# A change to a kernel

A Trainium2 kernel in raw Bass. Each change is traced through the code before it is run; then its result is given, and at the end why.

## The inputs

From the reference program:

~~~python
kernel_name = 'mk_gnn_resnorm_d1_gnn_r8_f1b6d4'
~~~

The reference program's inputs, by name, type and shape:

~~~text
x: float32 [6250, 128]
src: int32 [200000]
dst: int32 [200000]
L0_gnn_Wq: float32 [2, 128, 128]
L0_gnn_bq: float32 [2, 128]
L0_gnn_Wk: float32 [2, 128, 128]
L0_gnn_bk: float32 [2, 128]
L0_gnn_Wv: float32 [2, 128, 128]
L0_gnn_bv: float32 [2, 128]
L0_gnn_Wo: float32 [2, 128, 128]
L0_gnn_bo: float32 [2, 128]
L0_gnn_Wpos: float32 [2, 128, 128]
L0_gnn_bpos: float32 [2, 128]
L0_gnn_Wdeg: float32 [2, 1, 128]
L0_gnn_bdeg: float32 [2, 128]
L0_gnn_ln1_g: float32 [2, 128]
L0_gnn_ln1_b: float32 [2, 128]
L0_gnn_ln2_g: float32 [2, 128]
L0_gnn_ln2_b: float32 [2, 128]
L0_gnn_W1: float32 [2, 128, 512]
L0_gnn_b1: float32 [2, 512]
L0_gnn_W2: float32 [2, 512, 128]
L0_gnn_b2: float32 [2, 128]
~~~

## The kernel

This version passes the check below. Parts that the changes do not touch are left out, as marked.

~~~python
from contextlib import ExitStack
import concourse.bass as bass
from concourse import mybir
ALU = mybir.AluOpType
ACT = mybir.ActivationFunctionType
AX_X = mybir.AxisListType.X
F32 = mybir.dt.float32
I32 = mybir.dt.int32
BF16 = mybir.dt.bfloat16
U8 = mybir.dt.uint8
P = 128
N, D, H, L, FF, E = 6250, 128, 8, 2, 512, 200000
HD = D // H
NT = -(-N // P)
NP = NT * P
LAST = N - (NT - 1) * P
T = 8
CH = T * P
NC = -(-E // CH)
EP = NC * CH
HALF = P // 2
NW = (N - 1) // HALF + 1
QROWS = (NW - 1) * HALF + P
MW = D + H
FC = FF // P
QKV = 3 * D
FAR = 1 << 14
OUTSIDE = 255
LIMIT = 50.0
EPS = 1e-5
RING_KV = 4
WORK = 5
LAG = 1
EARLY = 2
CPT = -(-P * E // (N * CH))
HG = 32
HEAD_START = 8
OUT_TILES = 6
NEWTON = 3
RSQRT_MAGIC = float(0x5F3759DF)
class Counter:
    def __init__(self, sem):
        self.sem, self.value = sem, 0
class Lane:
    def __init__(self, done):
        self.done, self.queue, self.seen = done, [], {}
        self.before, self.regular, self.general = self.queue, [], []
    def done_point(self):
        return self.done, self.done.value
    def wait(self, *points):
        for counter, value in points:
            if self.seen.get(counter, 0) < value:
                self.seen[counter] = value
                self.queue.append(lambda e, s=counter.sem, v=value: e.wait_ge(s, v))
    def do(self, instruction, *args, after=(), **kw):
        self.wait(*after)
        self.done.value += 1
        self.queue.append(lambda e: instruction(*args, **kw).then_inc(self.done.sem, 1))
        return self.done, self.done.value
    def part(self, last, instruction, *args, after=(), **kw):
        if last:
            return self.do(instruction, *args, after=after, **kw)
        self.wait(*after)
        self.queue.append(lambda e: instruction(*args, **kw))
    def dma(self, counter, start, *args, after=(), **kw):
        self.wait(*after)
        counter.value += 16
        self.queue.append(lambda e: start(*args, **kw).then_inc(counter.sem, 16))
        return counter, counter.value
    def play(self, engine, irregular):
        for step in self.before:
            step(engine)
        is_irregular = engine.value_load(irregular, min_val=0, max_val=2 * NC)
        with engine.If(is_irregular == 0):
            for step in self.regular:
                step(engine)
        with engine.Else():
            for step in self.general:
                step(engine)
class Ring:
    def __init__(self, buffers):
        self.buffers, self.free, self.turn = buffers, [()] * len(buffers), 0
    def take(self):
        i = self.turn % len(self.buffers)
        self.turn += 1
        free, self.free[i] = self.free[i], None
        assert free is not None, "the buffer is still held"
        return i, self.buffers[i], free
def graph_transformer(nc, x, src, dst, Wq, bq, Wk, bk, Wv, bv, Wo, bo, Wpos, bpos, Wdeg, bdeg,
                      ln1_g, ln1_b, ln2_g, ln2_b, W1, b1, W2, b2, out):
    with ExitStack() as ctx:
        def sb(name, shape, dt=F32):
            return ctx.enter_context(nc.sbuf_tensor(name, shape, dt))
        def counter(name):
            return Counter(ctx.enter_context(nc.semaphore(name)))
        kv_table = [nc.dram_tensor(f"kv_table{l}", [NP, 2 * D], F32).ap() for l in range(L)]
        q_table = [nc.dram_tensor(f"q_table{l}", [QROWS, D], F32).ap() for l in range(L)]
        rel_table = nc.dram_tensor("rel_table", [EP], U8).ap()
        win_table = nc.dram_tensor("win_table", [NW, 2], I32).ap()
        x_all = sb("x_all", [P, NT, D])
        acc = sb("acc", [P, NW, MW])
        kv_ring = sb("kv_ring", [P, RING_KV, T, 2 * D])
        scratch = sb("scratch", [P, 5 * CH + 2 * T * MW])
# ... lines 104 to 109 left out
        att_clip = sb("att_clip", [P, T, H])
        work = sb("work", [P, WORK, 5 * P + QKV + MW + 32])
        w_qkv = sb("w_qkv", [P, L, QKV])
        b_qkv = sb("b_qkv", [P, L, QKV])
        w_pos = sb("w_pos", [P, L, D])
        w_o = sb("w_o", [P, L, D])
        w_1 = sb("w_1", [P, L, FF])
        w_2 = sb("w_2", [P, L, FC, D])
        w_deg = sb("w_deg", [NT, D])
        wz = sb("wz", [P, QKV])
        cols = sb("cols", [P, L, 8 + FC])
        rows = sb("rows", [1, L, 2, D])
# ... lines 122 to 133 left out
        any_base = sb("any_base", [P, 1])
        win_rows = sb("win_rows", [1, NW, 2], I32)
        iota_i = sb("iota_i", [P, P], I32)
        iota = sb("iota", [P, P])
# ... lines 138 to 140 left out
        window = sb("window", [1, NC], I32)
        deg_z = sb("deg_z", [P, NT])
        deg_zT = sb("deg_zT", [NT, P])
        n_bufs = 0
        def carve(size):
            nonlocal n_bufs
            n_bufs += size
            return scratch[:, n_bufs - size:n_bufs]
# ... lines 149 to 151 left out
        msg_ring = Ring([carve(T * MW).rearrange("p (t m) -> p t m", t=T) for _ in range(2)])
        accf = acc[:].rearrange("p w m -> p (w m)")
        in_acc = NW * MW // QKV
        def qkv_early(lo, hi):
            mem, first = (accf, 0) if lo < in_acc else (scratch, in_acc)
            return mem[:, (lo - first) * QKV:(hi - first) * QKV].rearrange("p (j n) -> p j n", n=QKV)
        spare = scratch[:, (NT - in_acc) * QKV:]
        src_lo = spare[:, 0:NC * T // 2].bitcast(BF16)
        stat = spare[:, NC * T // 2:NC * T // 2 + 14 * NT]
        deg_w = stat[:, 0:6 * NT]
        hist = kv_ring[:].rearrange("p a b c -> p (a b c)").bitcast(BF16)
        n_lo, n_hi = HALF * HG, NP // HALF * HG
        lo_ring = Ring([hist[:, i * n_lo:(i + 1) * n_lo].rearrange("p (v g) -> p v g", g=HG) for i in range(2)])
        hi_ring = Ring([hist[:, 2 * n_lo + i * n_hi:2 * n_lo + (i + 1) * n_hi].rearrange("p (v g) -> p v g", g=HG)
                        for i in range(2)])
        iota_rep = hist[:, 2 * (n_lo + n_hi):2 * n_lo + 3 * n_hi].rearrange("p (v g) -> p v g", g=HG)
        src_hi = hist[:, 2 * n_lo + 3 * n_hi:2 * n_lo + 3 * n_hi + NC * T]
        src_digits = [hist[:, 2 * i * NC * T:2 * (i + 1) * NC * T].bitcast(I32) for i in range(2)]
        by_chunk = sb("by_chunk", [1, 8, NC])
        first_i, last_i, base_i = (by_chunk[:, i, :].bitcast(I32) for i in range(3))
        base = by_chunk[:, 3, :]
        one_row = by_chunk[:, 4:8, :]
        psum = ctx.enter_context(nc.psum_tensor("psum", [P, 8, 512], F32))
        q_edge_ring = Ring([psum[:, 2 * i:2 * i + 2, :].rearrange("p b n -> p (b n)") for i in range(2)])
        sum_ring = Ring([psum[:, 4, 0:MW]])
        node_ring = Ring([psum[:, 5 + i, :] for i in range(3)])
        early_ring = Ring([psum[:, i, :] for i in range(5)])
        sp, pe, act, dve, pool = (Lane(counter(n)) for n in ("sp_done", "pe_done", "act_done", "dve_done", "pool_done"))
        c_const = counter("weights_in")
        c_x = counter("x_in")
        c_src, c_src_any = counter("src_in"), counter("src_in_any_order")
        c_dst, c_bounds = counter("dst_in"), counter("bounds_in")
        c_rel_out = counter("rel_out")
        c_q_out, c_kv_out = ([counter(f"{n}_out{i}") for i in range(WORK)] for n in ("q", "kv"))
        c_tables = [counter(f"first_tables_out{i}") for i in range(4)]
        c_zero = counter("zero_rows_out")
        c_win = counter("win_table_out")
        g_in, g_rows = counter("general_in"), counter("general_gathered")
        g_dve, g_pe, g_act = (counter(f"general_{n}") for n in ("dve", "pe", "act"))
        c_kv = [counter(f"gathered{i}") for i in range(RING_KV)]
        c_rel = [counter(f"rel_in{i}") for i in range(2)]
        c_qwin = [counter(f"q_win_in{i}") for i in range(2)]
        c_self = [counter(f"self_in{i}") for i in range(WORK)]
        c_xin = [counter(f"x_again{i}") for i in range(WORK)]
        c_out = [counter(f"out{i}") for i in range(WORK)]
        x_full = x[0:(NT - 1) * P, :].rearrange("(j p) f -> p j f", p=P)
        pad_x = dve.do(nc.vector.memset, x_all[:, NT - 1, :], 0.0)
        src_any_in = sp.dma(c_src_any, nc.sync.dma_start, src_idx[:], src.rearrange("(p k) -> p k", p=P))
        sp.dma(c_x, nc.sync.dma_start, x_all[:, 0:NT - 1, :], x_full)
        x_in = sp.dma(c_x, nc.sync.dma_start, x_all[0:LAST, NT - 1, :], x[(NT - 1) * P:N, :], after=[pad_x])
        def const(to, what):
            sp.dma(c_const, nc.sync.dma_start, to, what, allow_slow_non_contiguous=True)
        for l in range(L):
            for i, (W, b) in enumerate(((Wq, bq), (Wk, bk), (Wv, bv))):
                const(w_qkv[:, l, i * D:(i + 1) * D], W[l])
                const(b_qkv[:, l, i * D:(i + 1) * D], b[l].partition_broadcast(P))
            const(w_pos[:, l, :], Wpos[l])
            const(w_o[:, l, :], Wo[l])
            const(w_1[:, l, :], W1[l])
            const(w_2[:, l, :, :], W2[l].rearrange("(c p) n -> p c n", p=P))
            for i, v in enumerate((bpos, bdeg, ln1_g, ln1_b, ln2_g, ln2_b)):
                const(cols[:, l, i:i + 1], v[l].rearrange("(p a) -> p a", a=1))
            const(cols[:, l, 7:8], Wdeg[l, 0].rearrange("(p a) -> p a", a=1))
            const(cols[:, l, 8:8 + FC], b1[l].rearrange("(c p) -> p c", p=P))
            const(rows[0:1, l, 0, :], bo[l:l + 1, :])
            const(rows[0:1, l, 1, :], b2[l:l + 1, :])
        const(w_deg[:], Wdeg[1, 0].partition_broadcast(NT))
        weights_in = c_const, c_const.value
        chunks = dst.rearrange("(a c n) -> a c n", a=1, n=CH)
        act.dma(c_bounds, nc.scalar.dma_start, first_i[0:1, :].unsqueeze(2), chunks[:, :, 0:1],
                                             allow_slow_non_contiguous=True)
        act.dma(c_bounds, nc.scalar.dma_start, last_i[0:1, 0:NC - 1].unsqueeze(2), chunks[:, 0:NC - 1, CH - 1:CH],
                                             allow_slow_non_contiguous=True)
        act.dma(c_bounds, nc.scalar.dma_start, last_i[0:1, NC - 1:NC], dst[E - 1:E].rearrange("(a b) -> a b", a=1))
        bounds_in = c_bounds, c_bounds.value
        a = pool.do(nc.gpsimd.iota, iota_i[:], pattern=[[1, P]], base=0, channel_multiplier=0)
        iota_in = dve.do(nc.vector.tensor_copy, iota[:], iota_i[:], after=[a])
        rep_in = dve.do(nc.vector.tensor_copy, iota_rep, iota_i[:, 0:NP // HALF].unsqueeze(2).to_broadcast([P, NP // HALF, HG]), after=[a])
        a = pool.do(nc.gpsimd.memset, ones[:], 1.0)
        for t_, off in ((ident, 0), (down, -HALF), (up, HALF)):
            shapes_in = pool.do(nc.gpsimd.affine_select, out=t_[:], in_=ones[:], pattern=[[1, P]], compare_op=ALU.is_equal, fill=0.0, base=-off,
                channel_multiplier=-1, after=[a])
        part_p = dve.do(nc.vector.tensor_tensor, wz[:, 0:P], iota[:], ident[:], ALU.mult, after=[iota_in, shapes_in])
        part_in = dve.do(nc.vector.tensor_reduce, part[:], wz[:, 0:P], AX_X, ALU.add, after=[part_p])
        neg_part_in = dve.do(nc.vector.tensor_scalar, neg_part[:], part[:], -1.0, None, ALU.mult, after=[part_in])
        pool.do(nc.gpsimd.memset, small[:, 0:1], EPS)
        small_in = pool.do(nc.gpsimd.memset, small[:, 1:2], 1.5)
        zero_in = pool.do(nc.gpsimd.memset, zero_rows[:], 0.0)
        for l in range(L):
            zeros_out = act.dma(c_zero, nc.scalar.dma_start, q_table[l][NP:QROWS, :], zero_rows[:], after=[zero_in])
        a = pool.do(nc.gpsimd.iota, win_rows[:, :, 0], pattern=[[HALF, NW]], base=0, channel_multiplier=0)
        b = pool.do(nc.gpsimd.iota, win_rows[:, :, 1], pattern=[[1, NW]], base=0, channel_multiplier=0)
        win_out = act.dma(c_win, nc.scalar.dma_start, win_table.rearrange("(a w) b -> a w b", a=1), win_rows[:], after=[a, b])
        def ws(slot):
            w = work[:, slot, :]
            f = {"row": w[:, 0:P], "col": w[:, P:2 * P], "g": w[:, 2 * P:2 * P + 4 * P], "qkv": w[:, 5 * P:5 * P + QKV]}
            o = 5 * P + QKV
            return f, w[:, o:o + MW], w[:, o + MW:o + MW + 32]
        a = dve.do(nc.vector.tensor_scalar, src_digits[0], src_idx[:], HALF - 1, None, ALU.bitwise_and, after=[src_any_in])
# ... lines 251 to 253 left out
        dst_i = src_idx[:].rearrange("p (c t) -> p c t", t=T)
        dst_in = act.dma(c_dst, nc.scalar.dma_start, dst_i, dst.rearrange("(c p t) -> p c t", p=P, t=T), after=[digits_in])
        counts = psum[0:HALF, 6, 0:NP // HALF]
        n_steps = NC * T // HG
        def histogram():
            for s in range(n_steps):
                _, lo, lo_free = lo_ring.take()
                i, hi, hi_free = hi_ring.take()
                g = slice(s * HG, (s + 1) * HG)
                a = dve.do(nc.vector.tensor_tensor, lo, src_lo[:, g].unsqueeze(1).to_broadcast([P, HALF, HG]), iota_rep[:, 0:HALF, :], ALU.is_equal,
                    after=[digits_in, rep_in, *lo_free])
                a = dve.do(nc.vector.tensor_tensor, hi, src_hi[:, g].unsqueeze(1).to_broadcast([P, NP // HALF, HG]), iota_rep, ALU.is_equal,
                    after=[*hi_free])
                for k in range(HG):
                    b = pe.part(k == HG - 1, nc.tensor.matmul, counts, lo[:, :, k], hi[:, :, k],
                                start=s == 0 and k == 0, stop=s == n_steps - 1 and k == HG - 1, after=[a])
                lo_ring.free[i] = hi_ring.free[i] = [b]
                yield b
# ... lines 272 to 275 left out
        s2 = dve.do(nc.vector.tensor_scalar, b_qkv[:, :, 0:D], b_qkv[:, :, 0:D], HD ** -0.5, None, ALU.mult, after=[weights_in])
        weights_in = dve.do(nc.vector.tensor_tensor, cols[:, :, 6:7], cols[:, :, 0:1], cols[:, :, 1:2], ALU.add, after=[weights_in, s1, s2])
        a = dve.do(nc.vector.tensor_scalar, work[:, 0, 0:P], ones[:], cols[:, 0, 7:8], None, ALU.mult, after=[weights_in, shapes_in])
        wz_sum = pe.do(nc.tensor.matmul, psum[:, 7, 0:QKV], work[:, 0, 0:P], w_qkv[:, 0, :], start=True, stop=True, after=[a])
        def rsqrt(v, y, t, after):
            a = dve.do(nc.vector.tensor_scalar, t.bitcast(I32), v.bitcast(I32), 1, None, ALU.logical_shift_right, after=after)
            a = dve.do(nc.vector.tensor_scalar, y.bitcast(I32), t.bitcast(I32), -1.0, RSQRT_MAGIC, ALU.mult, ALU.add, after=[a])
            for _ in range(NEWTON):
                if v.shape[1] == 1:
                    a = dve.do(nc.vector.tensor_scalar, t, y, y, v, ALU.mult, ALU.mult, after=[a])
                else:
                    a = dve.do(nc.vector.tensor_tensor, t, y, y, ALU.mult, after=[a])
                    a = dve.do(nc.vector.tensor_tensor, t, t, v, ALU.mult, after=[a])
                a = dve.do(nc.vector.tensor_scalar, t, t, -0.5, 1.5, ALU.mult, ALU.add, after=[a])
                a = dve.do(nc.vector.tensor_tensor, y, y, t, ALU.mult, after=[a])
            return a
# ... lines 292 to 302 left out
        wz_in = dve.do(nc.vector.tensor_copy, wz[:], psum[:, 7, 0:QKV], after=[wz_sum])
        def chunk_windows():
# ... lines 305 to 337 left out
            return windows_in, steps_in, plan_in, rel_in, rel_out, src_in
        qkv_early_in = [None] * NT
        def transposed(xhat, ring, hT, after, g_col, b_col):
            i, ps, free = ring.take()
            a = pe.do(nc.tensor.transpose, ps[:, 0:P], xhat, ident[:], after=[*after, shapes_in, *free])
            yield
            a = act.do(nc.scalar.activation, hT, ps[:, 0:P], ACT.Identity, scale=g_col, bias=b_col, after=[a, weights_in])
            ring.free[i] = [a]
            yield a
        work_free = [[wz_in]] + [[] for _ in range(WORK - 1)]
        work_turn = [0]
        def take_work():
            s = work_turn[0] % WORK
            work_turn[0] += 1
            return s, work_free[s]
        def early(j):
            s, free = take_work()
            f, _, _ = ws(s)
            a = act.do(nc.scalar.activation, f["row"], x_all[:, j, :], ACT.Identity, scale=rstd0[:, j:j + 1], bias=shift0[:, j:j + 1],
                       after=[stats0, *free])
            yield
            for a in transposed(f["row"], early_ring, f["col"], [a], cols[:, 0, 2:3], cols[:, 0, 3:4]):
                yield
            i, ps, free = early_ring.take()
            pe.part(False, nc.tensor.matmul, ps[:, 0:P], w_pos[:, 0, :], f["col"], start=True, stop=False, after=[a, *free])
            a = pe.do(nc.tensor.matmul, ps[:, 0:P], ident[:], f["col"], start=False, stop=True)
            yield
            a = act.do(nc.scalar.activation, f["row"], ps[:, 0:P], ACT.Identity, bias=cols[:, 0, 6:7], after=[a])
            early_ring.free[i] = [a]
            yield
            i, ps, free = early_ring.take()
            a = pe.do(nc.tensor.matmul, ps[:, 0:QKV], f["row"], w_qkv[:, 0, :], start=True, stop=True, after=[a, *free])
            yield
            row = qkv_early(j, j + 1)[:, 0, :]
            a = act.do(nc.scalar.copy, row, ps[:, 0:QKV], after=[a])
            early_ring.free[i] = [a]
            work_free[s] = [a]
            qkv_early_in[j] = pool.do(nc.gpsimd.tensor_tensor, row, row, b_qkv[:, 0, :], ALU.add, after=[a])
        def pipeline(generators, width, between=None):
            waiting, active = list(generators), []
            while waiting or active:
                if waiting and len(active) < width:
                    active.append(waiting.pop(0))
                active = [g for g in active if next(g, True) is not True]
                if between is not None:
                    next(between, None)
        chunk_points = []
        def beside():
            for n, _ in enumerate(h_steps):
                if n == n_steps // 3:
                    chunk_points.extend(chunk_windows())
                yield
                yield
        pipeline([early(j) for j in range(NT)], WORK - 1, beside())
        windows_in, steps_in, plan_in, rel_in, rel_out, src_in = chunk_points
        for _ in h_steps:
            pass
        hist_done = (pe.done, pe.done.value)
        dw = [deg_w[:, i * NT:(i + 1) * NT] for i in range(5)]
        valid, deg, dev, sq, one = dw[0], dw[1], dw[2], dw[3], dw[4]
        a = pool.do(nc.gpsimd.affine_select, out=valid, in_=ones[:, 0:NT], pattern=[[-P, NT]], compare_op=ALU.is_ge,
                                              fill=0.0, base=N - 1, channel_multiplier=-1, after=[shapes_in, part_in])
        halves = stat[0:HALF, 12 * NT:14 * NT]
        b = dve.do(nc.vector.tensor_copy, halves, counts, after=[hist_done])
        halves = halves.rearrange("p (j h) -> p j h", h=2)
        pe.part(False, nc.tensor.matmul, psum[:, 7, 0:NT], ident[0:HALF, :], halves[:, :, 0], start=True, stop=False, after=[b])
        hist_done = pe.do(nc.tensor.matmul, psum[:, 7, 0:NT], up[0:HALF, :], halves[:, :, 1], start=False, stop=True)
        b = dve.do(nc.vector.scalar_tensor_tensor, out=deg, in0=psum[:, 7, 0:NT], scalar=1.0, in1=valid, op0=ALU.add, op1=ALU.mult, after=[a, hist_done, part_in])
        a = dve.do(nc.vector.tensor_reduce, one[:, 0:1], deg, AX_X, ALU.add, after=[b])
        total = psum[:, 7, 0:1]
        a = pe.do(nc.tensor.matmul, total, ones[:], one[:, 0:1], start=True, stop=True, after=[a])
        a = dve.do(nc.vector.tensor_scalar, one[:, 1:2], total, -1.0 / N, None, ALU.mult, after=[a])
        a = dve.do(nc.vector.scalar_tensor_tensor, out=dev, in0=deg, scalar=one[:, 1:2], in1=valid, op0=ALU.add, op1=ALU.mult, after=[a])
        a = dve.do(nc.vector.tensor_tensor, sq, dev, dev, ALU.mult, after=[a])
        a = dve.do(nc.vector.tensor_reduce, one[:, 2:3], sq, AX_X, ALU.add, after=[a])
        a = pe.do(nc.tensor.matmul, total, ones[:], one[:, 2:3], start=True, stop=True, after=[a])
        a = dve.do(nc.vector.tensor_scalar, one[:, 3:4], total, 1.0 / (N - 1), None, ALU.mult, after=[a])
        a = rsqrt(one[:, 3:4], one[:, 4:5], one[:, 5:6], [a])
        a = dve.do(nc.vector.tensor_scalar, one[:, 6:7], one[:, 4:5], one[:, 3:4], 1e-6, ALU.mult, ALU.add, after=[a])
        a = dve.do(nc.vector.reciprocal, one[:, 7:8], one[:, 6:7], after=[a])
        a = dve.do(nc.vector.tensor_scalar, deg_z[:], dev, one[:, 7:8], None, ALU.mult, after=[a])
        a = pe.do(nc.tensor.transpose, psum[0:NT, 7, 0:P], deg_z[:], ident[:], after=[a])
        deg_in = dve.do(nc.vector.tensor_copy, deg_zT[:], psum[0:NT, 7, 0:P], after=[a])
        node_ring.free = [[deg_in]] * 3
        def qkv_tile(l, j, s, xpT, after, ring):
            f, _, _ = ws(s)
            i, ps, free = ring.take()
            a = pe.do(nc.tensor.matmul, ps[:, 0:QKV], xpT, w_qkv[:, l, :], start=True, stop=True, after=[*after, *free])
            yield
            a = dve.do(nc.vector.tensor_tensor, f["qkv"], ps[:, 0:QKV], b_qkv[:, l, :], ALU.add, after=[a])
            ring.free[i] = [a]
            rows_ = slice(j * P, (j + 1) * P)
            kv = sp.dma(c_kv_out[s], nc.sync.dma_start, kv_table[l][rows_, :], f["qkv"][:, D:QKV], after=[a])
            q = sp.dma(c_q_out[s], nc.sync.dma_start, q_table[l][rows_, :], f["qkv"][:, 0:D])
            work_free[s] = [q, kv]
            kv_out[l].append(kv)
            q_out[l].append(q)
        q_out, kv_out = [[], []], [[], []]
        starts = [*range(0, in_acc, OUT_TILES), *range(in_acc, NT, OUT_TILES)]
        queues = (sp, nc.sync.dma_start), (act, nc.scalar.dma_start)
        for to, cols_, points, slots in ((kv_table[0], slice(D, QKV), kv_out[0], c_tables[0:2]), (q_table[0], slice(0, D), q_out[0], c_tables[2:4])):
            for n, (lo, hi) in enumerate(zip(starts, [*starts[1:], NT])):
                for j in range(lo, hi):
                    row = qkv_early(j, j + 1)[:, 0, cols_]
                    last = dve.do(nc.vector.scalar_tensor_tensor, out=row, in0=wz[:, cols_], scalar=deg_z[:, j:j + 1], in1=row,
                                  op0=ALU.mult, op1=ALU.add, after=[deg_in, wz_in, qkv_early_in[j]])
                lane, start = queues[n % 2]
                points.append(lane.dma(slots[n % 2], start, to[lo * P:hi * P, :].rearrange("(j p) n -> p j n", p=P),
                                       qkv_early(lo, hi)[:, :, cols_], after=[last]))
            points[:] = points[-2:]
        before_edges = [*q_out[0], *kv_out[0], last, rel_out, hist_done, plan_in, act.done_point()]
        acc_zero = dve.do(nc.vector.memset, accf, 0.0, after=before_edges)
        lanes = (sp, pe, act, dve, pool)
        for lane in lanes:
            lane.wait(plan_in, steps_in)
        early_free = [p for r in early_ring.free for p in r]
        scratch_free = before_edges
        counters = [v for v in (*[lane.done for lane in lanes], *c_q_out, *c_kv_out, *c_kv, *c_rel, *c_qwin, *c_self, *c_xin, *c_out)]
        snapshot = ([v.value for v in counters], [dict(lane.seen) for lane in lanes], [list(w) for w in work_free],
                    [list(f) for f in node_ring.free], work_turn[0])
        kv_free, rel_free, qwin_free, att_free = [], [], [], []
        prod_free, ok_free, acc_cleared = [], [], []
        acc_in, state = {}, {}
        def begin(queues):
            values, seen, free, node_free, turn = snapshot
            for v, value in zip(counters, values):
                v.value = value
            for lane, s_, queue in zip(lanes, seen, queues):
                lane.seen, lane.queue = dict(s_), queue
            for b in range(WORK):
                work_free[b] = list(free[b])
            work_turn[0] = turn
            node_ring.free = [list(f) for f in node_free]
            for r in (q_edge_ring, sum_ring, onehot_ring, onehotT_ring, msg_ring):
                r.free, r.turn = [early_free + scratch_free] * len(r.buffers), 0
            kv_free[:] = [[hist_done]] * RING_KV
            rel_free[:], qwin_free[:], att_free[:] = [[], []], [[], []], [[], []]
            prod_free[:], ok_free[:], acc_cleared[:] = scratch_free, [], []
            acc_in["last"] = acc_zero
            del q_out[1][:], kv_out[1][:]
            state.clear()
        def load_rel(c):
            b = c % 2
            r = sp.dma(c_rel[b], nc.sync.dma_start, rel_b[:, b, :], rel_table[c * CH:(c + 1) * CH].partition_broadcast(P),
                       after=[rel_out, *rel_free[b]])
            state[c] = {"rel": r}
        def load_queries(l, c):
            b = c % 2
            def q_load():
                w = nc.sync.value_load(window[0:1, c:c + 1], min_val=0, max_val=NW - 1)
                return nc.sync.dma_start(q_win[:, b, :], q_table[l][bass.ds(w * HALF, P), :])
            state[c]["q"] = sp.dma(c_qwin[b], q_load, after=[windows_in, zeros_out, *q_out[l], *qwin_free[b]])
        def gather(l, c):
            k = c % RING_KV
            pool.wait(src_in, *kv_out[l], *kv_free[k])
            for t in range(T):
                g = pool.dma(c_kv[k], nc.gpsimd.indirect_dma_start, kv_ring[:, k, t, :], None, kv_table[l],
                    bass.IndirectOffsetOnAxis(ap=src_idx[:, c * T + t:c * T + t + 1], axis=0))
            state.setdefault(("g", c), g)
            state[("g", c)] = g
        def exp_and_ln():
            act.queue.append(lambda e: e.preload_act_table_set("natural_log_exp_and_others"))
        def onehot(c):
            i, s_, free = onehot_ring.take()
            a = dve.do(nc.vector.tensor_tensor, s_, rel[:, c, :].unsqueeze(2).to_broadcast([P, T, P]), iota[:].unsqueeze(1).to_broadcast([P, T, P]),
                ALU.is_equal, after=[rel_in, iota_in, *free])
            state[c].update(S=s_, S_i=i, S_in=a)
        def onehotT(c):
            st = state[c]
            i, sT, free = onehotT_ring.take()
            a = act.do(nc.scalar.activation, sT, rel_b[:, c % 2, :], ACT.Abs, bias=neg_part[:], after=[st["rel"], neg_part_in, *free])
            rel_free[c % 2] = [a]
            a = act.do(nc.scalar.activation, sT, sT, ACT.Relu, bias=1.0, scale=-1.0, after=[a])
            st.update(ST=sT.rearrange("p (m t) -> p m t", t=T), ST_i=i, ST_in=a)
        def spread(c):
            st = state[c]
            i, ps, free = q_edge_ring.take()
            pe.wait(st["ST_in"], st["q"], *free)
            for t in range(T):
                a = pe.part(t == T - 1, nc.tensor.matmul, ps[:, t * P:(t + 1) * P], st["ST"][:, :, t], q_win[:, c % 2, :],
                            start=True, stop=True)
            onehotT_ring.free[st["ST_i"]] = [a]
            qwin_free[c % 2] = [a]
            st.update(qe=ps, qe_i=i, qe_in=a)
        def products(c):
            st = state[c]
            k = c % RING_KV
            a = dve.do(nc.vector.tensor_tensor, prod.rearrange("p (t d) -> p t d", t=T), st["qe"].rearrange("p (t d) -> p t d", t=T),
                                                 kv_ring[:, k, :, 0:D], ALU.mult,
                       after=[st["qe_in"], state[("g", c)], *prod_free])
            q_edge_ring.free[st["qe_i"]] = [a]
            st.update(prod_in=a)
        def scores(c):
            st = state[c]
            b = c % 2
            a = dve.do(nc.vector.tensor_reduce, att[:, b, :, :].rearrange("p t h -> p (t h)"),
                                                 prod.rearrange("p (g d) -> p g d", d=HD), AX_X, ALU.add,
                       after=[st["prod_in"], *att_free[b]])
            prod_free[:] = [a]
            d = dve.do(nc.vector.tensor_tensor, att_ok[:], att[:, b], att[:, b], ALU.is_equal, after=[a, *ok_free])
            a = dve.do(nc.vector.tensor_scalar, att_clip[:], att[:, b], -LIMIT, LIMIT, ALU.max, ALU.min, after=[a, *ok_free])
            a = dve.do(nc.vector.tensor_tensor, att[:, b], att_clip[:], att_ok[:], ALU.mult, after=[a, d])
            ok_free[:] = [a]
            st.update(att_in=a)
        def weights_of(c):
            st = state[c]
            b = c % 2
            mi, m_, free = msg_ring.take()
            a = act.do(nc.scalar.activation, m_[:, :, D:MW], att[:, b], ACT.Exp, after=[st["att_in"], *free])
            att_free[b] = [a]
            st.update(m=m_, m_i=mi, ex_in=a)
        def messages(c):
# ... lines 550 to 561 left out
            msg_ring.free[st["m_i"]] = [b]
            st.update(sum=ps, sum_i=i, sum_in=b)
        def accumulate(c):
            st = state.pop(c)
            def add():
                w = nc.vector.value_load(window[0:1, c:c + 1], min_val=0, max_val=NW - 1)
                row = acc[:, bass.ds(w, 1), :].rearrange("p a m -> p (a m)")
                return nc.vector.tensor_tensor(row, row, st["sum"], ALU.add)
            a = dve.do(add, after=[st["sum_in"], acc_in["last"], *acc_cleared])
            acc_in["last"] = a
            acc_in["chunks"] = c + 1
            sum_ring.free[st["sum_i"]] = [a]
        def statistics(j, tiny, after):
            a = dve.do(nc.vector.bn_stats, tiny[:, 0:6], x_all[:, j, :], after=after)
            return dve.do(nc.vector.bn_aggr, tiny[:, 6:8], tiny[:, 0:6], after=[a])
        def normalised(j, tiny, to, a):
            mean, v, y, t = (tiny[:, i:i + 1] for i in (6, 8, 9, 10))
            a = act.do(nc.scalar.activation, v, tiny[:, 7:8], ACT.Identity, bias=small[:, 0:1], after=[a, small_in])
            a = act.do(nc.scalar.activation, t, v, ACT.Ln, after=[a])
            a = act.do(nc.scalar.activation, y, t, ACT.Exp, scale=-0.5, after=[a])
            a = act.do(nc.scalar.activation, t, y, ACT.Square, after=[a])
            a = act.do(nc.scalar.activation, t, t, ACT.Copy, scale=v, after=[a])
            a = act.do(nc.scalar.activation, t, t, ACT.Identity, scale=-0.5, bias=small[:, 1:2], after=[a])
            a = act.do(nc.scalar.activation, y, y, ACT.Copy, scale=t, after=[a])
            yield
            a = dve.do(nc.vector.tensor_scalar, to, x_all[:, j, :], mean, y, ALU.subtract, ALU.mult, after=[a])
            yield a
        def node_tile(l, j):
# ... lines 590 to 598 left out
            a = dve.do(nc.vector.tensor_tensor, f["row"], f["qkv"][:, 0:D], f["qkv"][:, D:2 * D], ALU.mult, after=[a])
            a = dve.do(nc.vector.tensor_reduce, sa, f["row"].rearrange("p (h d) -> p h d", d=HD), AX_X, ALU.add, after=[a])
# ... lines 601 to 618 left out
            if 2 * j + 1 < NW:
                parts.append((up, acc[:, 2 * j + 1, :]))
            pe.wait(a, acc_in["last"], *free)
            pe.part(False, nc.tensor.matmul, ps[:, 0:MW], ident[:], own, start=True, stop=False)
            for n, (m_, what) in enumerate(parts):
# ... lines 624 to 634 left out
            a = dve.do(nc.vector.tensor_tensor, f["row"].rearrange("p (h d) -> p h d", d=HD),
                                                 ps[:, 0:D].rearrange("p (h d) -> p h d", d=HD),
                                                 den.unsqueeze(2).to_broadcast([P, H, HD]), ALU.mult, after=[b])
# ... lines 638 to 640 left out
            a = pe.do(nc.tensor.transpose, ps[:, 0:P], f["row"], ident[:], after=[a, *free])
# ... lines 642 to 676 left out
            if l + 1 < L:
# ... lines 678 to 691 left out
                yield
                yield from qkv_tile(l + 1, j, s, f["row"], [a], node_ring)
            else:
                n = n_real
                a = dve.do(nc.vector.tensor_tensor, x_all[0:n, j, :], x_all[0:n, j, :], f["qkv"][0:n, D:2 * D], ALU.add, after=[a, x_in_again])
                b = statistics(j, tiny, [a])
                for a in normalised(j, tiny, f["col"], b):
                    yield
                a = sp.dma(c_out[s], nc.sync.dma_start, out[j * P:j * P + n, :], f["col"][0:n, :], after=[a])
                work_free[s] = [a]
        def outputs_written():
            sp.wait(*[(c, c.value) for c in (*c_out, *c_q_out, *c_kv_out)], rel_out, zeros_out, win_out)
        DVE_OPS = 11
        def general_edges(l):
# ... lines 706 to 710 left out
            N_IN = 5
            def load_steps(e):
                n = general_n[e]
                window_number = e.alloc_register(f"window_number{l}")
                with e.Fori(0, NC) as c:
                    chunk = e.snap(c)
                    w0 = e.value_load(window[0:1, bass.ds(chunk, 1)], min_val=0, max_val=NW - 1)
                    count = e.value_load(passes[0:1, bass.ds(chunk, 1)], min_val=1, max_val=NT)
                    e.reg_mov(window_number, w0)
                    with e.Fori(0, count):
                        e.wait_ge(g_dve.sem, e.snap(n) * DVE_OPS + 1)
                        w = e.snap(window_number, min_val=0, max_val=NW - 1)
                        edges = bass.ds(chunk * CH, CH)
                        for to, what in ((any_idx[:], src[edges].rearrange("(p t) -> p t", p=P)),
                                         (any_dst[:], dst[edges].rearrange("(p t) -> p t", p=P)),
                                         (any_dst_b, dst[edges].partition_broadcast(P)),
                                         (any_win[:], win_table[bass.ds(w, 1), :].rearrange("a b -> (a b)").partition_broadcast(P)),
                                         (q0, q_table[l][bass.ds(w * HALF, P), :])):
                            e.dma_start(to, what).then_inc(g_in.sem, 16)
                        e.reg_add(window_number, window_number, 2)
                        e.reg_add(n, n, 1)
            def over_steps(e, body):
                n = general_n[e]
                total = e.value_load(steps[0:1, 0:1], min_val=NC, max_val=NC + NW)
                with e.Fori(0, total):
                    body(e, e.snap(n))
            def gather_step(e, n):
                e.wait_ge(g_in.sem, n * (16 * N_IN) + 16 * N_IN)
                e.reg_add(general_n[e], general_n[e], 1)
                for t in range(T):
                    e.indirect_dma_start(rows_in[:, t, :], None, kv_table[l],
                                         bass.IndirectOffsetOnAxis(ap=any_idx[:, t:t + 1], axis=0)).then_inc(g_rows.sem, 16)
            def product_step(e, n):
                e.wait_ge(g_dve.sem, n * DVE_OPS + 5)
                e.wait_ge(g_in.sem, n * (16 * N_IN) + 16 * N_IN)
                ST = any_ST.rearrange("p (m t) -> p m t", t=T)
                for t in range(T):
                    last = e.matmul(any_q[:, t * P:(t + 1) * P], ST[:, :, t], q0, start=True, stop=True)
                last.then_inc(g_pe.sem, 1)
                e.wait_ge(g_dve.sem, n * DVE_OPS + 11)
                for t in range(T):
                    last = e.matmul(any_sum, any_S[:, t, :], any_msg[:, t, :], start=t == 0, stop=t == T - 1)
                last.then_inc(g_pe.sem, 1)
                e.reg_add(general_n[e], general_n[e], 1)
            def exp_step(e, n):
                e.wait_ge(g_dve.sem, n * DVE_OPS + 10)
                e.activation(any_msg[:, :, D:MW], score, ACT.Exp).then_inc(g_act.sem, 1)
                e.reg_add(general_n[e], general_n[e], 1)
            def vector_step(e, n):
                done = [1]
                def op(instruction, *args):
                    instruction(*args).then_inc(g_dve.sem, 1)
                    done[0] += 1
                    e.wait_ge(g_dve.sem, n * DVE_OPS + done[0])
                e.wait_ge(g_in.sem, n * (16 * N_IN) + 16 * N_IN)
                op(e.tensor_copy, any_base[:], any_win[:, 0:1])
                op(e.tensor_scalar, any_rel[:], any_dst[:], any_base[:], None, ALU.subtract)
                op(e.tensor_tensor, any_S, any_rel[:].unsqueeze(2).to_broadcast([P, T, P]),
                   iota[:].unsqueeze(1).to_broadcast([P, T, P]), ALU.is_equal)
                op(e.tensor_scalar, any_ST, any_dst_b, any_base[:], part[:], ALU.subtract, ALU.is_equal)
                e.wait_ge(g_pe.sem, n * 2 + 1)
                e.wait_ge(g_rows.sem, n * (16 * T) + 16 * T)
                op(e.tensor_tensor, prod.rearrange("p (t d) -> p t d", t=T), any_q.rearrange("p (t d) -> p t d", t=T),
                   rows_in[:, :, 0:D], ALU.mult)
                op(e.tensor_reduce, score.rearrange("p t h -> p (t h)"), prod.rearrange("p (g d) -> p g d", d=HD), AX_X, ALU.add)
                op(e.tensor_tensor, att_ok[:], score, score, ALU.is_equal)
                op(e.tensor_scalar, score, score, -LIMIT, LIMIT, ALU.max, ALU.min)
                op(e.tensor_tensor, score, score, att_ok[:], ALU.mult)
                e.wait_ge(g_act.sem, n + 1)
                op(e.tensor_tensor, any_msg[:, :, 0:D].rearrange("p t (h d) -> p t h d", d=HD),
                   rows_in[:, :, D:2 * D].rearrange("p t (h d) -> p t h d", d=HD),
                   any_msg[:, :, D:MW].unsqueeze(3).to_broadcast([P, T, H, HD]), ALU.mult)
                e.wait_ge(g_pe.sem, n * 2 + 2)
                e.reg_add(general_n[e], general_n[e], 1)
                w = e.value_load(any_win[0:1, 1:2], min_val=0, max_val=NW - 1)
                row = acc[:, bass.ds(w, 1), :].rearrange("p a m -> p (a m)")
                op(e.tensor_tensor, row, row, any_sum, ALU.add)
            start = [windows_in, steps_in, win_out, zeros_out, acc_zero, *q_out[l], *kv_out[l], *acc_cleared, *early_free,
                     *[lane.done_point() for lane in (pe, act, dve)]]
            for lane, body in ((sp, load_steps), (pool, gather_step), (pe, product_step), (act, exp_step), (dve, vector_step)):
                lane.wait(*start)
                if l == 0:
                    lane.queue.append(general_begin)
                if lane is sp:
                    lane.queue.append(load_steps)
                else:
                    lane.queue.append(lambda e, body=body: over_steps(e, body))
            acc_in["last"] = dve.do(nc.vector.memset, any_base[:], 0.0)
            acc_in["chunks"] = NC
        general_n = {}
        def general_begin(e):
            general_n[e] = e.alloc_register("general_step")
            e.reg_mov(general_n[e], 0)
        begin([lane.general for lane in lanes])
        dve.queue.append(lambda e: e.memset(any_base[:], 0.0).then_inc(g_dve.sem, 1))
        for l in range(L):
            exp_and_ln()
            general_edges(l)
            pipeline([node_tile(l, j) for j in range(NT)], WORK - 1)
        outputs_written()
        begin([lane.regular for lane in lanes])
        for l in range(L):
            active, waiting = [], [node_tile(l, j) for j in range(NT)]
            acc_in["chunks"] = 0
            def advance():
                active[:] = [g for g in active if next(g, True) is not True]
            exp_and_ln()
            for c in range(RING_KV):
                gather(l, c)
            for c in range(2):
                load_rel(c)
                load_queries(l, c)
            for c in range(2):
                onehotT(c)
                load_rel(c + 2)
            spread(0)
            load_queries(l, 2)
            onehot(0)
            for c in range(NC):
                if c + 1 < NC:
                    spread(c + 1)
                products(c)
                scores(c)
                weights_of(c)
                if c + 2 < NC:
                    onehotT(c + 2)
                if c + 3 < NC:
                    load_queries(l, c + 3)
                if c + 4 < NC:
                    load_rel(c + 4)
                if c + 1 < NC:
                    onehot(c + 1)
                advance()
                if c > 0:
                    accumulate(c - 1)
                messages(c)
                if c + RING_KV < NC:
                    gather(l, c + RING_KV)
                if c == NC - 1:
                    accumulate(c)
                elif waiting and len(active) < WORK - 1 and c + EARLY >= CPT * (NT - len(waiting) + 1) + LAG:
                    active.append(waiting.pop(0))
                advance()
            while active or waiting:
                if waiting and len(active) < WORK - 1:
                    active.append(waiting.pop(0))
                advance()
            state.clear()
        outputs_written()
        with nc.Block() as block:
            block.sync(lambda e: sp.play(e, irregular[0:1, 0:1]))
            block.tensor(lambda e: pe.play(e, irregular[0:1, 0:1]))
# ... lines 863 to 865 left out
_PARAMS = ["Wq", "bq", "Wk", "bk", "Wv", "bv", "Wo", "bo", "Wpos", "bpos", "Wdeg", "bdeg",
           "ln1_g", "ln1_b", "ln2_g", "ln2_b", "W1", "b1", "W2", "b2"]
def kernel(**inputs):
# ... lines 869 to 877 left out
    args = [nc.dram_tensor(f"in_{k}", a.shape, mybir.dt.from_np(a.dtype), kind="ExternalInput").ap()
            for k, a in arrays.items()]
    args.append(nc.dram_tensor("out_0", (N, D), F32, kind="ExternalOutput").ap())
# ... lines 881 to 884 left out
~~~

## The check

Each version is built for the chip and then run in the instruction-level simulator with its race detector on. The run must end, and the outputs must be finite and agree with the reference within bounds. A version can fail by a data race, a semaphore race, a deadlock, NaN or inf, wrong values, a read of memory that it has not written, or a refusal by the build. The simulator fills memory that was never written with NaN and refuses most reads of bytes that still belong to an earlier tile.

## Change 1, to the kernel above

~~~diff
--- before.py
+++ after.py
@@ -183,7 +183,7 @@
         c_dst, c_bounds = counter("dst_in"), counter("bounds_in")
         c_rel_out = counter("rel_out")
         c_q_out, c_kv_out = ([counter(f"{n}_out{i}") for i in range(WORK)] for n in ("q", "kv"))
-        c_tables = [counter(f"first_tables_out{i}") for i in range(4)]
+        c_tables = [counter(f"first_tables_out{i}") for i in range(8)]
         c_zero = counter("zero_rows_out")
         c_win = counter("win_table_out")
         g_in, g_rows = counter("general_in"), counter("general_gathered")
@@ -433,25 +433,28 @@
             kv_out[l].append(kv)
             q_out[l].append(q)
         q_out, kv_out = [[], []], [[], []]
-        starts = [*range(0, in_acc, OUT_TILES), *range(in_acc, NT, OUT_TILES)]
+        in_scratch = [(lo, min(lo + OUT_TILES, NT)) for lo in range(in_acc, NT, OUT_TILES)]
+        in_sums = [(lo, min(lo + OUT_TILES, in_acc)) for lo in range(0, in_acc, OUT_TILES)]
         queues = (sp, nc.sync.dma_start), (act, nc.scalar.dma_start)
-        for to, cols_, points, slots in ((kv_table[0], slice(D, QKV), kv_out[0], c_tables[0:2]), (q_table[0], slice(0, D), q_out[0], c_tables[2:4])):
-            for n, (lo, hi) in enumerate(zip(starts, [*starts[1:], NT])):
-                for j in range(lo, hi):
-                    row = qkv_early(j, j + 1)[:, 0, cols_]
-                    last = dve.do(nc.vector.scalar_tensor_tensor, out=row, in0=wz[:, cols_], scalar=deg_z[:, j:j + 1], in1=row,
-                                  op0=ALU.mult, op1=ALU.add, after=[deg_in, wz_in, qkv_early_in[j]])
-                lane, start = queues[n % 2]
-                points.append(lane.dma(slots[n % 2], start, to[lo * P:hi * P, :].rearrange("(j p) n -> p j n", p=P),
-                                       qkv_early(lo, hi)[:, :, cols_], after=[last]))
-            points[:] = points[-2:]
+        scratch_out = []
+        for to, cols_, points, slots in ((kv_table[0], slice(D, QKV), kv_out[0], c_tables[0:4]), (q_table[0], slice(0, D), q_out[0], c_tables[4:8])):
+            for groups, out_points, slots in ((in_scratch, scratch_out, slots[0:2]), (in_sums, points, slots[2:4])):
+                for n, (lo, hi) in enumerate(groups):
+                    for j in range(lo, hi):
+                        row = qkv_early(j, j + 1)[:, 0, cols_]
+                        last = dve.do(nc.vector.scalar_tensor_tensor, out=row, in0=wz[:, cols_], scalar=deg_z[:, j:j + 1], in1=row,
+                                      op0=ALU.mult, op1=ALU.add, after=[deg_in, wz_in, qkv_early_in[j]])
+                    lane, start = queues[n % 2]
+                    out_points.append(lane.dma(slots[n % 2], start, to[lo * P:hi * P, :].rearrange("(j p) n -> p j n", p=P),
+                                               qkv_early(lo, hi)[:, :, cols_], after=[last]))
+                out_points[:] = [(c, c.value) for c in c_tables if c.value and c in [point[0] for point in out_points]]
+            points += scratch_out[-2:]
         before_edges = [*q_out[0], *kv_out[0], last, rel_out, hist_done, plan_in, act.done_point()]
-        acc_zero = dve.do(nc.vector.memset, accf, 0.0, after=before_edges)
         lanes = (sp, pe, act, dve, pool)
         for lane in lanes:
             lane.wait(plan_in, steps_in)
         early_free = [p for r in early_ring.free for p in r]
-        scratch_free = before_edges
+        scratch_free = [*scratch_out, last, rel_out, hist_done, plan_in, act.done_point()]
         counters = [v for v in (*[lane.done for lane in lanes], *c_q_out, *c_kv_out, *c_kv, *c_rel, *c_qwin, *c_self, *c_xin, *c_out)]
         snapshot = ([v.value for v in counters], [dict(lane.seen) for lane in lanes], [list(w) for w in work_free],
                     [list(f) for f in node_ring.free], work_turn[0])
@@ -473,9 +476,11 @@
             kv_free[:] = [[hist_done]] * RING_KV
             rel_free[:], qwin_free[:], att_free[:] = [[], []], [[], []], [[], []]
             prod_free[:], ok_free[:], acc_cleared[:] = scratch_free, [], []
-            acc_in["last"] = acc_zero
             del q_out[1][:], kv_out[1][:]
             state.clear()
+        def clear_acc():
+            acc_cleared[:] = [act.do(nc.scalar.memzero, acc[:, NW // 2:, :], after=before_edges)]
+            acc_in["last"] = dve.do(nc.vector.memset, acc[:, 0:NW // 2, :], 0.0, after=before_edges)
         def load_rel(c):
             b = c % 2
             r = sp.dma(c_rel[b], nc.sync.dma_start, rel_b[:, b, :], rel_table[c * CH:(c + 1) * CH].partition_broadcast(P),
@@ -785,7 +790,7 @@
                 w = e.value_load(any_win[0:1, 1:2], min_val=0, max_val=NW - 1)
                 row = acc[:, bass.ds(w, 1), :].rearrange("p a m -> p (a m)")
                 op(e.tensor_tensor, row, row, any_sum, ALU.add)
-            start = [windows_in, steps_in, win_out, zeros_out, acc_zero, *q_out[l], *kv_out[l], *acc_cleared, *early_free,
+            start = [windows_in, steps_in, win_out, zeros_out, acc_in["last"], *q_out[l], *kv_out[l], *acc_cleared, *early_free,
                      *[lane.done_point() for lane in (pe, act, dve)]]
             for lane, body in ((sp, load_steps), (pool, gather_step), (pe, product_step), (act, exp_step), (dve, vector_step)):
                 lane.wait(*start)
@@ -805,6 +810,8 @@
         dve.queue.append(lambda e: e.memset(any_base[:], 0.0).then_inc(g_dve.sem, 1))
         for l in range(L):
             exp_and_ln()
+            if l == 0:
+                clear_acc()
             general_edges(l)
             pipeline([node_tile(l, j) for j in range(NT)], WORK - 1)
         outputs_written()
@@ -826,6 +833,8 @@
             spread(0)
             load_queries(l, 2)
             onehot(0)
+            if l == 0:
+                clear_acc()
             for c in range(NC):
                 if c + 1 < NC:
                     spread(c + 1)
~~~

### Trace

1. The diff, hunk by hunk.
- `c_tables` grows from 4 counters to 8.
- The single list `starts` becomes `in_scratch` and `in_sums`. The correction ops and table DMAs now run scratch groups first, then the groups held in `acc`. `scratch_out` collects the points of the DMAs that read scratch.
- `acc_zero` is removed. `scratch_free` no longer holds the points of the `acc` groups.
- `begin` no longer sets `acc_in["last"]`. The new `clear_acc` zeroes `acc` on two engines, ScalarE for `acc[:, NW // 2:, :]` and VectorE for `acc[:, 0:NW // 2, :]`.
- `general_edges` waits on `acc_in["last"]` instead of `acc_zero`.
- `clear_acc()` is called at `l == 0` in the general path before `general_edges`, and in the regular path after `onehot(0)`.

2. Constants. NT = 49, NW = 98, MW = 136 and QKV = 384. `in_acc` = 13328 // 384 = 34. Tiles 0 to 33 lie in `accf[:, 0:13056]` and tiles 34 to 48 in `scratch[:, 0:5760]`. Scratch is 5120 + 2176 = 7296 wide. `spare` is the last 1536 columns, of which 784 + 686 = 1470 are used.

3. Semaphore count. Five lanes, 7 input and relation counters, 10 table-out counters, 8 `c_tables`, 2 for zero and window rows, 5 general, and 4 + 2 + 2 + 15 ring counters make 60. The Trainium skill's overview gives 256 per core, so four more fit.

4. Group bounds. `in_scratch` = (34,40), (40,46), (46,49). `in_sums` = (0,6), (6,12), (12,18), (18,24), (24,30), (30,34). Together they cover 0 to 48 once each. No group straddles 34, so `qkv_early(lo, hi)` picks one memory for each. The last sums group ends at 34*384 = 13056, inside 13328.

5. Does rebinding `slots` in the inner loop spoil `slots[2:4]`? The inner tuple is built before the first inner binding, so both slices come from the outer list. The outer loop rebinds `slots` on its next trip. KV uses counters 0,1 for scratch and 2,3 for sums; Q uses 4,5 and 6,7.

6. Point lists by hand.
- KV scratch, n = 0,1,2: c0 reaches 32, c1 reaches 16. The comprehension reads `out_points` before the slice is assigned, giving `scratch_out` = [(c0,32),(c1,16)].
- KV sums, six DMAs: c2 = 48, c3 = 48. `points += scratch_out[-2:]` extends `kv_out[0]` in place to c2, c3, c0, c1.
- Q scratch: c4 = 32, c5 = 16, and `scratch_out` becomes c0, c1, c4, c5 in the order of `c_tables`.
- Q sums: c6 = 48, c7 = 48. `q_out[0]` is c6, c7, plus the last two of `scratch_out`, c4 and c5.

Every DMA is covered by the final value of its counter.

7. Could a wait on a shared counter be met by other increments? The Trainium skill's DMA page warns that an intermediate threshold on a semaphore shared by two DMAs in flight proves nothing. Every wait on `c_tables` uses the full total (16, 32 or 48), taken after the last DMA of that counter, and no later code adds to them. The total needs every increment.

8. Correction ops. Each waits `qkv_early_in[j]`. With j = 34 first, the VectorE lane's `seen` may already cover the Pool values of lower tiles, so those waits are skipped; a larger count on `pool_done` includes the lower ones. KV DMAs read columns 128:384 while Q corrections write 0:128, so they do not overlap. Each DMA waits the last op of its own group.

9. `scratch_free` = scratch DMAs, `last`, `rel_out`, `hist_done`, `plan_in` and ScalarE's done point. Which scratch accesses might be dropped? The dropped points c2, c3, c6, c7 read only `accf`. `src_lo` was read by VectorE `is_equal` ops counted before `last`. `stat` was used by VectorE, by ScalarE in `early`, covered by its done point, by matmuls inside `hist_done`, by the ones-matmuls whose results VectorE waited for, and by `valid` from Pool, also waited. Unit by unit, the edge buffers and `prod` still wait for all of them. PSUM banks 0 to 4 had ScalarE readers, covered by `early_free` and the done point. Part of `chunk_windows` is left out; its result points used here, `rel_out` and `plan_in`, remain.

10. Readers of the first tables. `gather(0, c)` waits `*kv_out[0]`, all four points; `load_queries` waits `*q_out[0]`, all four, plus `zeros_out`. `general_edges` waits both lists. The kv ring, an alias of `hist`, still waits `hist_done`.

11. `clear_acc` versus earlier users of `acc`. Both instructions wait `before_edges`, which holds all eight table points and `last`. Pool's adds and ScalarE's copies to these rows precede `last` through `qkv_early_in`. The two engines write window rows 49:98 and 0:49, which are disjoint and together total 98.

12. Who sees both clears? In the regular path `accumulate(0)` has `after=[st["sum_in"], acc_in["last"], *acc_cleared]`: the VectorE memset and the ScalarE memzero. Accumulate 0 is issued at c = 1. CPT = 4, so the first node tile is appended when c + 2 >= 5, at c = 3. PE then waits `acc_in["last"]`, a VectorE op behind both clears. The middle and last chunks chain through `acc_in["last"]`. `node_tile` is partly left out; its printed acc read is behind that wait.

13. Stale `acc_in["last"]`. After the general path it holds a large VectorE value. In the layer loop before the regular `clear_acc()`, the calls are `exp_and_ln`, `gather`, `load_rel`, `load_queries`, `onehotT`, `spread` and `onehot`, none of which reads it. Node generators do not run on creation. The question closes at `if l == 0: clear_acc()` ahead of the chunk loop.

14. General path. `clear_acc` sets `acc_in["last"]` and `acc_cleared`, both in `start`, and all five lanes wait on `start`. At l = 1, `acc_in["last"]` is the VectorE `any_base` memset of layer 0, later than the old `acc_zero`. The general buffers in scratch are thus still behind `before_edges` transitively.

15. Deadlock? The ScalarE memzero sits after `onehotT(0)` and `onehotT(1)` and waits only for points issued in the common part, its own done count included. The VectorE memset follows `onehot(0)` and waits for the same points. No point in `before_edges` depends on a branch instruction. The counters restored by `begin` start after the common part, which no longer counts the old memset, and the snapshot is taken after that removal.

16. The operand of `nc.scalar.memzero`: fp32 SBUF, 128 partitions from 0, 49*136 = 6664 elements, under ScalarE's 64K. ScalarE may write SBUF. Columns 13056 to 13327 of `accf` had no earlier writer among the printed lines, so a memzero built as zero times its own content might carry NaN. The call takes only a destination, and its meaning is a pure write; nothing printed shows a self-read. The Trainium skill does not say how it lowers. This stays the residual risk.

17. Weighing. Order, counts, coverage and both paths close. The riskiest new access is the ScalarE clear of windows 49 to 97 against VectorE accumulation, closed by `*acc_cleared` in `accumulate` and in `start`. No fault is established, so a pass is forecast, with a remainder for the lowering of memzero and the unprinted lines.

Verdict before the run: it passes the check (chance of passing: 85 in 100).

### Result

The version passed the check.

## Why change 1 passed

A near version failed with a semaphore race:

~~~text
SemaphoreRace: DVE (I-36377) waits for semaphore $122 first_tables_out0 >= 16, which can be met by SP (I-98) (incremented it to 16) and also by SP (I-106) (incremented it to 80): on hardware the wait may pass after either.
~~~

From that version to this one:

~~~diff
--- before.py
+++ after.py
@@ -184,5 +184,5 @@
         c_rel_out = counter("rel_out")
         c_q_out, c_kv_out = ([counter(f"{n}_out{i}") for i in range(WORK)] for n in ("q", "kv"))
-        c_tables = [counter(f"first_tables_out{i}") for i in range(4)]
+        c_tables = [counter(f"first_tables_out{i}") for i in range(8)]
         c_zero = counter("zero_rows_out")
         c_win = counter("win_table_out")
@@ -434,21 +434,20 @@
             q_out[l].append(q)
         q_out, kv_out = [[], []], [[], []]
-        starts = [*range(0, in_acc, OUT_TILES), *range(in_acc, NT, OUT_TILES)]
-        groups = list(zip(starts, [*starts[1:], NT]))
-        groups = groups[::-1]
-        in_scratch = sum(lo >= in_acc for lo, hi in groups)
+        in_scratch = [(lo, min(lo + OUT_TILES, NT)) for lo in range(in_acc, NT, OUT_TILES)]
+        in_sums = [(lo, min(lo + OUT_TILES, in_acc)) for lo in range(0, in_acc, OUT_TILES)]
+        queues = (sp, nc.sync.dma_start), (act, nc.scalar.dma_start)
         scratch_out = []
-        queues = (sp, nc.sync.dma_start), (act, nc.scalar.dma_start)
-        for to, cols_, points, slots in ((kv_table[0], slice(D, QKV), kv_out[0], c_tables[0:2]), (q_table[0], slice(0, D), q_out[0], c_tables[2:4])):
-            for n, (lo, hi) in enumerate(groups):
-                for j in range(lo, hi):
-                    row = qkv_early(j, j + 1)[:, 0, cols_]
-                    last = dve.do(nc.vector.scalar_tensor_tensor, out=row, in0=wz[:, cols_], scalar=deg_z[:, j:j + 1], in1=row,
-                                  op0=ALU.mult, op1=ALU.add, after=[deg_in, wz_in, qkv_early_in[j]])
-                lane, start = queues[n % 2]
-                points.append(lane.dma(slots[n % 2], start, to[lo * P:hi * P, :].rearrange("(j p) n -> p j n", p=P),
-                                       qkv_early(lo, hi)[:, :, cols_], after=[last]))
-            scratch_out += points[:in_scratch]
-            points[:] = points[-2:]
+        for to, cols_, points, slots in ((kv_table[0], slice(D, QKV), kv_out[0], c_tables[0:4]), (q_table[0], slice(0, D), q_out[0], c_tables[4:8])):
+            for groups, out_points, slots in ((in_scratch, scratch_out, slots[0:2]), (in_sums, points, slots[2:4])):
+                for n, (lo, hi) in enumerate(groups):
+                    for j in range(lo, hi):
+                        row = qkv_early(j, j + 1)[:, 0, cols_]
+                        last = dve.do(nc.vector.scalar_tensor_tensor, out=row, in0=wz[:, cols_], scalar=deg_z[:, j:j + 1], in1=row,
+                                      op0=ALU.mult, op1=ALU.add, after=[deg_in, wz_in, qkv_early_in[j]])
+                    lane, start = queues[n % 2]
+                    out_points.append(lane.dma(slots[n % 2], start, to[lo * P:hi * P, :].rearrange("(j p) n -> p j n", p=P),
+                                               qkv_early(lo, hi)[:, :, cols_], after=[last]))
+                out_points[:] = [(c, c.value) for c in c_tables if c.value and c in [point[0] for point in out_points]]
+            points += scratch_out[-2:]
         before_edges = [*q_out[0], *kv_out[0], last, rel_out, hist_done, plan_in, act.done_point()]
         lanes = (sp, pe, act, dve, pool)
~~~

The change frees `scratch` before all table DMAs have landed, so some waits must name only the DMAs that read `scratch`. That is where it could most easily break. In the near version nine reversed groups alternate over two counters, so `slots[0]` takes five DMAs and reaches 80. `scratch_out += points[:in_scratch]` keeps the points (counter 0, 16), (counter 1, 16) and (counter 0, 32). The message names `first_tables_out0 >= 16`, met by I-98 or by I-106, which takes it to 80. The waiting DVE instruction is likely the first user of `scratch_free`, in `onehot`.

The rule comes from the message and from the Trainium skill's DMA page. A DMA adds its 16 in parts from separate engines, so increments of a later DMA in flight can fill an earlier threshold.

Here `slots[0:2]` and `slots[2:4]`, cut from eight counters, keep scratch DMAs apart from those that read `acc`. `out_points[:] = [(c, c.value) ...]` then turns each point into its counter's total: 32 and 16 for scratch, 48 and 48 for `acc`, for each table. No later DMA adds to these counters, so a wait for the total needs every increment.

The delayed clear holds through `*acc_cleared` and `acc_in["last"]` in `accumulate`, and both again in `start`.

On a chip. No chip run of this version is shown, and a pass in the simulator leaves that open.

The trace in hindsight. The forecast was right. Steps 6 and 7 decided it: they list the final values 32, 16, 48 and 48 per table and test the shared-counter question that the near version fails. Recounting gives the same group bounds, 60 printed semaphores, 13328 columns of `acc` and first node tile at c = 3. The pass settles step 16's doubt for the simulator: `memzero` brought no NaN from columns 13056 to 13327; how it lowers is still unprinted. Steps 9, 12 and 14 rest partly on left-out lines of `chunk_windows`, `node_tile` and `general_edges`. Whether this run took the general branch is not shown, so step 14 rests on the code alone.

To carry over. When a change splits a series of DMAs so that some waits need only the first ones, check for every wait that each increment of its counter that it does not count is ordered after the wait or after the increments that it counts; naming the counter's final total, with DMAs outside the waited set on other counters, is one way to get this.
